# A change to a kernel

A Trainium2 kernel in Tile for eight cores. Each change is traced through the code before it is run; then its result is given, and at the end why.

## The inputs

From the reference program:

~~~python
kernel_name = 'mk_hybrid_d1_jaxref_r4_f88e99'
~~~

The reference program's inputs, by name, type and shape, before any split over the cores:

~~~text
L0_attn_a_x: bfloat16 [8, 1024, 256]
L0_attn_a_ln_w: bfloat16 [256]
L0_attn_a_ln_b: bfloat16 [256]
L0_attn_a_Wq: bfloat16 [256, 256]
L0_attn_a_Wk: bfloat16 [256, 256]
L0_attn_a_Wv: bfloat16 [256, 512]
L0_attn_a_Wg: bfloat16 [256, 512]
L0_attn_a_g_norm_w: bfloat16 [128]
L0_attn_a_Wo: bfloat16 [512, 256]
L0_attn_b_wq: bfloat16 [256, 256]
L0_attn_b_bq: bfloat16 [256]
L0_attn_b_wk: bfloat16 [256, 256]
L0_attn_b_bk: bfloat16 [256]
L0_attn_b_wv: bfloat16 [256, 256]
L0_attn_b_bv: bfloat16 [256]
L0_attn_b_wo: bfloat16 [256, 256]
L0_attn_b_bo: bfloat16 [256]
L0_attn_b_rel_bias: bfloat16 [32, 16]
L0_ffn_W_r: bfloat16 [256, 256]
L0_ffn_W_k: bfloat16 [256, 256]
L0_ffn_W_v: bfloat16 [256, 256]
L0_ffn_mu_r: bfloat16 [256]
L0_ffn_mu_k: bfloat16 [256]
~~~

## The kernel

This version passes the check below.

~~~python
import contextlib
import ml_dtypes
import numpy as np
import concourse.bass as bass
from concourse import mybir
from concourse.libnrt import PhysicalAddress
from concourse.replica_groups import (
    get_dma_mask_from_physical,
    logical_to_physical_core_id,
)
BF = mybir.dt.bfloat16
F32 = mybir.dt.float32
ACT = mybir.ActivationFunctionType
ALU = mybir.AluOpType
EPS = 1e-5
T, D, NB = 1024, 256, 8
bf16 = ml_dtypes.bfloat16
def input_shard_spec():
    return {"L0_attn_a_x": (("core_a", "core_b", "hbm"), None, None)}
def _tables():
    p = np.arange(128)
    t = np.arange(T)
    d = p % 64
    inv = 1.0 / 10000.0 ** (np.arange(0, 64, 2, dtype=np.float64) / 64)
    ang = t[None, :] * inv[d % 32][:, None]
    sign = np.where(d < 32, -1.0, 1.0)[:, None]
    cos, sin = np.cos(ang), np.sin(ang) * sign
    cs = np.zeros((128, NB, 2, 4, 128))
    for s in range(4):
        pair = s % 2
        h = 2 * pair + p // 64
        g = np.log(1.0 - 2.0 ** (-5.0 - h))[:, None] * (t[None, :] + 1)
        w = np.exp(g) * 64**-0.5 if s < 2 else np.exp(-g)
        cs[:, :, 0, s, :] = (cos * w).reshape(128, NB, 128)
        cs[:, :, 1, s, :] = (sin * w).reshape(128, NB, 128)
    ident = np.eye(128)
    flip = np.eye(128)[::-1]
    causal = (p[None, :] >= p[:, None]).astype(np.float64)
    same = (p[:, None] // 32 == p[None, :] // 32) * (p[:, None] % 32 < 16).astype(np.float64)
    pick = same * (p[:, None] % 32 < 16) * (p[None, :] % 32 == 16)
    ones = np.ones((128, 1))
    n = np.arange(384) - 127
    bucket = np.where(
        n < 16,
        np.maximum(n, 0),
        np.minimum(
            31,
            16
            + (
                np.log(np.maximum(n, 1).astype(np.float32) / np.float32(16))
                / np.float32(np.log(128 / 16))
                * np.float32(16)
            ).astype(np.int32),
        ),
    )
    oneh = np.zeros((128, 384 + 128))
    oneh[bucket, np.arange(384)] += 1.0
    oneh[31, :384] -= 1.0
    oneh[0, 384:] += 1.0
    oneh[31, 384:] -= 1.0
    const = np.concatenate([ident, causal, flip, same, pick, oneh, ones, np.ones((128, 4))], axis=1)
    return cs.astype(bf16), const.astype(bf16)
def kernel(tc, ins, outs):
    nc = tc.nc
    v, g, a, pe, sp = nc.vector, nc.gpsimd, nc.scalar, nc.tensor, nc.sync
    out = outs[0]
    cs_np, const_np = _tables()
    cs_d = nc.inline_tensor(cs_np.reshape(128, -1), name="rope_tab")
    const_d = nc.inline_tensor(const_np, name="const_tab")
    NC_ = const_np.shape[1]
    kc_d = nc.dram_tensor("standin_scratch", [4, 128], BF)
    toep_d = nc.dram_tensor("toep_scratch", [16, 384], BF)
    groups = [list(range(8))]
    with (
        tc.sbuf_pool(name="const", bufs=1) as cp,
        tc.sbuf_pool(name="state", bufs=1) as st,
        tc.sbuf_pool(name="ovl", bufs=1) as ov,
        tc.sbuf_pool(name="work", bufs=3) as wk,
        tc.sbuf_pool(name="probs", bufs=5) as pr,
        tc.psum_pool(name="pacc", bufs=1) as pacc,
    ):
        banks = contextlib.ExitStack()
        P = {
            "s": banks.enter_context(tc.psum_pool(name="psa", bufs=3)),
            "r": banks.enter_context(tc.psum_pool(name="pre", bufs=2)),
            "f": banks.enter_context(tc.psum_pool(name="pff", bufs=1)),
            "q": banks.enter_context(tc.psum_pool(name="pqq", bufs=1)),
        }
        x_all = st.tile([128, NB, D], BF, name="x_all")
        x_in = ins["L0_attn_a_x"][0].rearrange("(n p) d -> p n d", p=128)
        const = cp.tile([128, NC_], BF, name="const")
        cs = ov.tile([128, NB, 2, 4, 128], BF, name="cs", offset=16384)
        cs_src = cs_d[:].rearrange("p (n c s t) -> p n c s t", n=NB, c=2, s=4)
        def wload(name, kt, n, off=None):
            if off is None:
                t_ = cp.tile([128, kt, n], BF, name=name)
            else:
                t_ = ov.tile([128, kt, n], BF, name=name, offset=off)
            sp.dma_start(t_[:], ins[name].rearrange("(k p) n -> p k n", p=128))
            return t_
        vrow = ov.tile([16, 128], BF, name="vrow", offset=7168)
        brow = cp.tile([128, 4, 32], BF, name="brow")
        g.memset(brow[:], 0.0)
        relb = cp.tile([128, 16], BF, name="relb")
        g.memset(relb[:], 0.0)
        sp.dma_start(x_all[:, 0:2], x_in[:, 0:2])
        sp.dma_start(const[:, 0:256], const_d[:, 0:256])
        wq = wload("L0_attn_a_Wq", 2, 256)
        wk_ = wload("L0_attn_a_Wk", 2, 256)
        vecs = [("L0_attn_a_ln_w", 2), ("L0_attn_a_ln_b", 2), ("L0_ffn_mu_r", 2), ("L0_ffn_mu_k", 2), ("L0_attn_a_g_norm_w", 1)]
        row = 0
        for nm, k in vecs:
            sp.dma_start(vrow[row:row + k, :], ins[nm].rearrange("(k p) -> k p", p=128))
            row += k
        sp.dma_start(cs[:, 0], cs_src[:, 0])
        wv = wload("L0_attn_a_Wv", 2, 512)
        wg = wload("L0_attn_a_Wg", 2, 512)
        sp.dma_start(cs[:, 1], cs_src[:, 1])
        raw = {}
        def rload(i, nm):
            raw[nm] = wload(nm, 2, 256, off=1024 * i)
        sp.dma_start(const[:, 256:NC_], const_d[:, 256:NC_])
        sp.dma_start(relb[0:32, :], ins["L0_attn_b_rel_bias"][:, :])
        rload(0, "L0_ffn_W_r")
        rload(1, "L0_ffn_W_k")
        rload(2, "L0_ffn_W_v")
        wo_r = wload("L0_attn_a_Wo", 4, 256)
        rload(3, "L0_attn_b_wk")
        rload(4, "L0_attn_b_wq")
        for i, nm in enumerate(["L0_attn_b_bq", "L0_attn_b_bk"]):
            sp.dma_start(brow[4 * i:4 * i + 4, :, 0:16], ins[nm].rearrange("(g r i) -> g r i", g=4, r=4))
        sp.dma_start(brow[4:8, :, 16], const_d[4:8, 1153:1157])
        sp.dma_start(x_all[:, 2:8], x_in[:, 2:8])
        sp.dma_start(cs[:, 2:4], cs_src[:, 2:4])
        rload(5, "L0_attn_b_wv")
        bvb = cp.tile([128, 256], BF, name="bvb")
        bob = cp.tile([128, 256], BF, name="bob")
        sp.dma_start(bvb[:], ins["L0_attn_b_bv"][:].partition_broadcast(128))
        sp.dma_start(bob[:], ins["L0_attn_b_bo"][:].partition_broadcast(128))
        rload(6, "L0_attn_b_wo")
        sp.dma_start(cs[:, 4:8], cs_src[:, 4:8])
        ident = const[:, 0:128]
        causal = const[:, 128:256]
        flip = const[:, 256:384]
        same = const[:, 384:512]
        pick = const[:, 512:640]
        oneh = const[:, 640:1024]
        oneh0 = const[:, 1024:1152]
        onec = const[:, 1152:1153]
        wqr = cp.tile([128, 2, 256], BF, name="wqr")
        wkr = cp.tile([128, 2, 256], BF, name="wkr")
        for src, dst, cp_ in ((wq, wqr, a.copy), (wk_, wkr, g.tensor_copy)):
            sv = src[:].rearrange("p k (h e) -> p (k h) e", e=64)
            dv = dst[:].rearrange("p k (h e) -> p (k h) e", e=64)
            cp_(dv[:, :, 0:32], sv[:, :, 32:64])
            cp_(dv[:, :, 32:64], sv[:, :, 0:32])
        psw = pacc.tile([128, 16], BF, name="ps_vecs", tag="acc")
        pe.transpose(psw[:, 0:9], vrow[0:9, :], ident[0:9, 0:9])
        vf = cp.tile([128, 16], F32, name="vf")
        v.tensor_copy(vf[:, 0:9], psw[:, 0:9])
        lnwf, lnbf, gnwf = vf[:, 0:2], vf[:, 2:4], vf[:, 8:9]
        muf = vf[:, 4:8]
        nmuf = vf[:, 9:13]
        wo_s = wo_r
        bqk = cp.tile([128, 8], BF, name="bqk")
        def setup_scales():
            v.tensor_scalar(nmuf, muf, -1.0, 1.0, ALU.mult, ALU.add)
            v.tensor_scalar(wo_s[:], wo_r[:], gnwf, 0.5, ALU.mult, ALU.mult)
        def setup_bqk():
            ps = pacc.tile([128, 8], BF, name="ps_bqk", tag="acc")
            pe.transpose(ps[:], brow[0:8].rearrange("g r i -> g (r i)"), ident[0:8, 0:8])
            v.tensor_copy(bqk[:], ps[:])
        def wtrans(nm, key):
            ps = pacc.tile([128, 4, 128], BF, name="ps_tr", tag="acc")
            r_ = raw[nm]
            for kt in range(2):
                for dt_ in range(2):
                    pe.transpose(ps[:, kt * 2 + dt_, :], r_[:, dt_, kt * 128:kt * 128 + 128], ident)
            return ps
        def wplain(nm, scale=None):
            ps = wtrans(nm, nm)
            t_ = cp.tile([128, 2, 256], BF, name="T" + nm)
            src = ps[:].rearrange("p (k d) e -> p k (d e)", k=2)
            if scale is None:
                a.copy(t_[:], src)
            else:
                v.tensor_scalar(t_[:], src, scale, None, ALU.mult)
            return t_
        def wslot(nm):
            ps = wtrans(nm, nm)
            t_ = cp.tile([128, 2, 16, 32], BF, name="S" + nm)
            v.memset(t_[:].rearrange("p k h e -> p (k h e)").bitcast(F32), 0.0)
            a.copy(t_[:, :, :, 0:16], ps[:].rearrange("p (k d) (h e) -> p k (d h) e", k=2, e=16))
            return t_
        def setup_standin():
            sqw = wk.tile([128, 2, 512], BF, name="sqw", bufs=1)
            wf = W["bk"][:].rearrange("p k h e -> p k (h e)")
            a.activation(sqw[:], wf, ACT.Square)
            ps = pacc.tile([128, 4], F32, name="ps_kn", tag="acc")
            for gi in range(4):
                for kt in range(2):
                    pe.matmul(ps[:, gi:gi + 1], lhsT=sqw[:, kt, gi * 128:gi * 128 + 128], rhs=onec, start=(kt == 0), stop=(kt == 1))
            bsq = wk.tile([128, 4], F32, name="bsq", bufs=1)
            v.tensor_tensor(bsq[:], bqk[:, 4:8], bqk[:, 4:8], ALU.mult)
            nsq = wk.tile([128, 4], BF, name="nsq", bufs=1)
            v.tensor_tensor(nsq[:], ps[:], bsq[:], ALU.add)
            ps2 = pacc.tile([128, 4], F32, name="ps_kn2", tag="acc")
            pe.matmul(ps2[:], lhsT=same, rhs=nsq[:], start=True, stop=True)
            yield
            ks = wk.tile([128, 4], F32, name="ks", bufs=1)
            v.tensor_copy(ks[:], ps2[:])
            kr_ = wk.tile([128, 4], F32, name="krms", bufs=1)
            g.tensor_tensor(kr_[:], ks[:], phalf[:], ALU.pow)
            kb_ = wk.tile([128, 4], BF, name="krmsb", bufs=1)
            v.tensor_scalar(kb_[:], kr_[:], -2.3 / 3.19, None, ALU.mult)
            v.tensor_tensor(Wc[:], pick.unsqueeze(1).to_broadcast([128, 4, 128]), kb_[:].unsqueeze(2).to_broadcast([128, 4, 128]), ALU.mult)
            kcol = wk.tile([128, 4], BF, name="kcol", bufs=1)
            v.tensor_scalar(kcol[:], kr_[:], 1.15 / 3.19, None, ALU.mult)
            yield
            pst = pacc.tile([4, 128], BF, name="ps_kc", tag="acc")
            pe.transpose(pst[:], kcol[:], ident)
            krow = wk.tile([4, 128], BF, name="krow", bufs=1)
            v.tensor_copy(krow[:], pst[:])
            sp.dma_start(kc_d[:], krow[:])
            kbc = wk.tile([128, 16], BF, name="kbc", bufs=1)
            kcv = kc_d[:].rearrange("g (r i) -> (g r) i", i=32)[:, 0]
            sp.dma_start(kbc[:], kcv.partition_broadcast(128))
            wsum = wk.tile([128, 2, 16], F32, name="wsum", bufs=1)
            v.tensor_reduce(wsum[:], W["bq"][:, :, :, 0:16], axis=mybir.AxisListType.X, op=ALU.add)
            v.tensor_tensor(W["bq"][:, :, :, 16], wsum[:], kbc[:].unsqueeze(1).to_broadcast([128, 2, 16]), ALU.mult)
        def wshift(nm, m):
            ps = wtrans(nm, nm)
            ta = cp.tile([128, 2, 256], BF, name="A" + nm)
            tb_ = cp.tile([128, 2, 256], BF, name="B" + nm)
            src = ps[:].rearrange("p (k d) e -> p k (d e)", k=2)
            for kt in range(2):
                v.tensor_scalar(ta[:, kt], src[:, kt], muf[:, m * 2 + kt:m * 2 + kt + 1], None, ALU.mult)
                v.tensor_scalar(tb_[:, kt], src[:, kt], nmuf[:, m * 2 + kt:m * 2 + kt + 1], None, ALU.mult)
            return ta, tb_
        nhalf = cp.tile([128, 4], F32, name="nhalf")
        v.memset(nhalf[:], -0.5)
        phalf = cp.tile([128, 4], F32, name="phalf")
        v.memset(phalf[:], 0.5)
        Wc = cp.tile([128, 4, 128], BF, name="Wc")
        ET = cp.tile([128, 16, 2, 128], BF, name="ET")
        e0 = cp.tile([128, 16], BF, name="e0")
        def setup_bias():
            psv = pacc.tile([16, 384], F32, name="ps_vec", tag="acc")
            pe.matmul(psv[:], lhsT=relb[:], rhs=oneh, start=True, stop=True)
            vec = wk.tile([16, 384], BF, name="vec", bufs=1)
            a.activation(vec[:], psv[:], ACT.Exp)
            sp.dma_start(toep_d[:], vec[:])
            rev = ov.tile([128, 16, 256], BF, name="rev", offset=8192)
            td = toep_d[:]
            sp.dma_start(rev[:], bass.AP(tensor=td.tensor, offset=0, ap=[[1, 128], [384, 16], [1, 256]]))
            ps0 = pacc.tile([128, 16], F32, name="ps_e0", tag="acc")
            pe.matmul(ps0[:], lhsT=oneh0, rhs=relb[:], start=True, stop=True)
            a.activation(e0[:], ps0[:], ACT.Exp)
            return rev
        def flip_bias_():
            rev = W["rev"]
            for i in range(8):
                psf = pacc.tile([128, 2, 2, 128], F32, name="ps_flip", tag="acc")
                pe.matmul(psf[:].rearrange("p a b c -> p (a b c)"), lhsT=flip, rhs=rev[:, 2 * i:2 * i + 2, :].rearrange("p a b -> p (a b)"), start=True, stop=True)
                for j in range(2):
                    a.copy(ET[:, 2 * i:2 * i + 2, j, :], psf[:, :, 1 - j, :])
                yield
        xlT = [st.tile([128, 2, 1 + T], BF, name=f"xlT{i}") for i in range(2)]
        for t_ in xlT:
            g.memset(t_[:, :, 0:1], 0.0)
        KT = st.tile([128, 4, T], BF, name="KT")
        Qc = st.tile([128, 4, T], BF, name="Qc")
        Qr = [st.tile([128, 16, 128], BF, name=f"Qr{i}") for i in range(2)]
        for i, t_ in enumerate(Qr):
            (v if i % 2 else g).memset(t_[:].rearrange("p h t -> p (h t)").bitcast(F32), 0.0)
        accS = st.tile([128, NB, 272], F32, name="accS")
        Vp = st.tile([128, NB, 16, 17], BF, name="Vp")
        Vf = st.tile([128, NB, 16, 17], BF, name="Vf")
        S32 = st.tile([128, 2, 128], F32, name="S32")
        Sb = [st.tile([128, 2, 128], BF, name=f"Sb{i}") for i in range(2)]
        qm = [st.tile([128, 2, 2, 128], BF, name=f"qm{i}") for i in range(2)]
        for t_ in qm:
            g.memset(t_[:], 0.0)
        g.memset(Vp[:, :, :, 16:17], 1.0)
        yout = st.tile([128, NB, D], BF, name="yout")
        def ln_stats(src):
            st6 = wk.tile([128, 6], F32, name="st6")
            mv = wk.tile([128, 2], F32, name="mv")
            v.bn_stats(st6[:], src)
            v.bn_aggr(mv[:], st6[:])
            return mv
        def norm_T(src, k, pool):
            st6 = wk.tile([128, 2, 6], F32, name="st6p")
            mv = wk.tile([128, 2, 2], F32, name="mvp")
            for i in range(k):
                v.bn_stats(st6[:, i], src[:, i])
            for i in range(k):
                v.bn_aggr(mv[:, i], st6[:, i])
            ve = wk.tile([128, 2], F32, name="vep")
            r_ = wk.tile([128, 2], F32, name="rrp")
            v.tensor_scalar(ve[:, 0:k], mv[:, 0:k, 1], EPS, None, ALU.add)
            g.tensor_tensor(r_[:, 0:k], ve[:, 0:k], nhalf[:, 0:k], ALU.pow)
            xn = wk.tile([128, 2, 256], BF, name="xn", bufs=2)
            ps = P[pool].tile([128, 2, 2, 128], BF, name="ps_nT", tag="ps")
            for i in range(k):
                v.tensor_scalar(xn[:, i], src[:, i], mv[:, i, 0:1], r_[:, i:i + 1], ALU.subtract, ALU.mult)
                for kt in range(2):
                    pe.transpose(ps[:, kt, i, :], xn[:, i, kt * 128:kt * 128 + 128], ident)
            return ps
        x2b = st.tile([128, NB, D], F32, name="x2b")
        shift = st.tile([128, NB], F32, name="shift")
        def retention(n, x1):
            xt = x_all[:, n, :]
            early = n < 4
            mv = ln_stats(xt)
            ve = wk.tile([128, 2], F32, name="ve2")
            rr = wk.tile([128, 2], F32, name="rr2")
            v.tensor_scalar(ve[:, 0:1], mv[:, 1:2], EPS, None, ALU.add)
            v.tensor_scalar(ve[:, 1:2], mv[:, 1:2], 1.0 + EPS, EPS * EPS, ALU.mult, ALU.add)
            g.tensor_tensor(rr[:], ve[:], nhalf[:, 0:2], ALU.pow)
            nn = wk.tile([128, 256], BF, name="nn")
            v.tensor_scalar(nn[:], xt, mv[:, 0:1], rr[:, 1:2], ALU.subtract, ALU.mult)
            psn = P["r"].tile([128, 2, 128], BF, name="ps_nn", tag="ps")
            for kt in range(2):
                pe.transpose(psn[:, kt, :], nn[:, kt * 128:kt * 128 + 128], ident)
            r1 = wk.tile([128, 1], F32, name="r1")
            v.tensor_scalar(r1[:], rr[:, 0:1], 1.0, None, ALU.add)
            v.tensor_tensor(shift[:, n:n + 1], mv[:, 0:1], rr[:, 0:1], ALU.mult)
            nT = wk.tile([128, 2, 128], BF, name="nT")
            for kt in range(2):
                a.activation(nT[:, kt, :], psn[:, kt, :], ACT.Identity, bias=lnbf[:, kt:kt + 1], scale=lnwf[:, kt:kt + 1])
            yield
            rp = P["s" if early else "r"]
            tg_ = "s" if early else "ps"
            psq = rp.tile([128, 4, 128], F32, name="ps_q", tag=tg_)[:]
            psr = rp.tile([128, 4, 128], F32, name="ps_r", tag=tg_)[:]
            for ps, w0, w1 in ((psq, wq, wk_), (psr, wqr, wkr)):
                for s in range(4):
                    w = w0 if s < 2 else w1
                    for kt in range(2):
                        pe.matmul(ps[:, s, :], lhsT=w[:, kt, (s % 2) * 128:(s % 2) * 128 + 128], rhs=nT[:, kt, :], start=(kt == 0), stop=(kt == 1))
            rcs = wk.tile([128, 2, 4, 128], BF, name="rcs", bufs=2)
            rc, rs = rcs[:, 0], rcs[:, 1]
            if early:
                a.copy(rc, psq)
                a.copy(rs, psr)
                v.tensor_tensor(rcs[:], rcs[:], cs[:, n], ALU.mult)
            else:
                v.tensor_tensor(rc[:], psq, cs[:, n, 0], ALU.mult)
                v.tensor_tensor(rs[:], psr, cs[:, n, 1], ALU.mult)
            kT = wk.tile([128, 2, 128], BF, name="kT")
            v.tensor_tensor(kT[:], rc[:, 2:4], rs[:, 2:4], ALU.add)
            qmt = qm[n % 2]
            v.tensor_tensor(qmt[0:64, :, 0, :], rc[0:64, 0:2], rs[0:64, 0:2], ALU.add)
            v.tensor_tensor(qmt[64:128, :, 1, :], rc[64:128, 0:2], rs[64:128, 0:2], ALU.add)
            yield
            psv = rp.tile([128, 512], F32, name="ps_v", tag=tg_)[:]
            psg = rp.tile([128, 512], F32, name="ps_g", tag=tg_)[:]
            for kt in range(2):
                pe.matmul(psv, lhsT=nT[:, kt, :], rhs=wv[:, kt, :], start=(kt == 0), stop=(kt == 1))
            vb = wk.tile([128, 512], BF, name="vb")
            a.copy(vb[:], psv)
            for kt in range(2):
                pe.matmul(psg, lhsT=nT[:, kt, :], rhs=wg[:, kt, :], start=(kt == 0), stop=(kt == 1))
            tg = wk.tile([128, 512], BF, name="tg")
            a.activation(tg[:], psg, ACT.Tanh, scale=0.5)
            sg = tg
            v.scalar_tensor_tensor(sg[:], tg[:], 1.0, psg, ALU.add, ALU.mult)
            yield
            if n < NB - 1:
                psk = P["r"].tile([128, 2, 128], BF, name="ps_k", tag="ps")
                for pair in range(2):
                    pe.transpose(psk[:, pair, :], kT[:, pair, :], ident)
                kt_ = wk.tile([128, 2, 128], BF, name="ktok")
                v.tensor_copy(kt_[:], psk[:])
                psm = P["r"].tile([128, 2, 128], F32, name="ps_m", tag="ps")
                for h_ in range(4):
                    o_ = 64 * (h_ % 2)
                    pe.matmul(psm[o_:o_ + 64, h_ // 2, :], lhsT=kt_[:, h_ // 2, o_:o_ + 64], rhs=vb[:, h_ * 128:h_ * 128 + 128], start=True, stop=True)
                if n == 0:
                    v.tensor_copy(S32[:], psm[:])
                else:
                    v.tensor_tensor(S32[:], psm[:], S32[:], ALU.add)
                a.copy(Sb[(n + 1) % 2][:], S32[:])
            yield
            psa = P["r"].tile([128, 4, 128], F32, name="ps_a", tag="ps")
            for pair in range(2):
                pe.matmul(psa[:, 2 * pair:2 * pair + 2, :].rearrange("p a b -> p (a b)"), lhsT=kT[:, pair, :], rhs=qmt[:, pair].rearrange("p a b -> p (a b)"), start=True, stop=True)
            am = wk.tile([128, 4, 128], BF, name="am")
            v.tensor_tensor(am[:], psa[:], causal.unsqueeze(1).to_broadcast([128, 4, 128]), ALU.mult)
            pso = P["r"].tile([128, 4, 128], F32, name="ps_o", tag="ps")
            for h_ in range(4):
                pe.matmul(pso[:, h_, :], lhsT=am[:, h_, :], rhs=vb[:, h_ * 128:h_ * 128 + 128], start=True, stop=(n == 0))
                if n > 0:
                    pe.matmul(pso[:, h_, :], lhsT=qmt[:, h_ // 2, h_ % 2, :], rhs=Sb[n % 2][:, h_ // 2, :], start=False, stop=True)
            yield
            ss = wk.tile([128, 4], F32, name="ss")
            sq = wk.tile([128, 512], BF, name="sq", bufs=1)
            for h_ in range(4):
                a.activation(sq[:, h_ * 128:h_ * 128 + 128], pso[:, h_, :], ACT.Square, scale=128.0**-0.5, accum_out=ss[:, h_:h_ + 1])
            sse = wk.tile([128, 4], F32, name="sse")
            ro = wk.tile([128, 4], F32, name="ro")
            v.tensor_scalar(sse[:], ss[:], EPS, None, ALU.add)
            g.tensor_tensor(ro[:], sse[:], nhalf[:], ALU.pow)
            og = wk.tile([128, 4, 128], BF, name="og")
            v.tensor_tensor(og[:].rearrange("p a b -> p (a b)"), pso[:].rearrange("p a b -> p (a b)"), sg[:], ALU.mult)
            ogn = og
            g.tensor_tensor(ogn[:], og[:], ro[:].unsqueeze(2).to_broadcast([128, 4, 128]), ALU.mult)
            yield
            pst = P["r"].tile([128, 4, 128], BF, name="ps_ot", tag="ps")
            for h_ in range(4):
                pe.transpose(pst[:, h_, :], ogn[:, h_, :], ident)
            oT = wk.tile([128, 4, 128], BF, name="oT")
            (a.copy if early else v.tensor_copy)(oT[:], pst[:])
            yield
            psy = P["r"].tile([128, 256], F32, name="ps_y", tag="ps")
            for h_ in range(4):
                pe.matmul(psy[:], lhsT=oT[:, h_, :], rhs=wo_s[:, h_, :], start=(h_ == 0), stop=(h_ == 3))
            v.scalar_tensor_tensor(x1, xt, r1[:, 0:1], psy[:], ALU.mult, ALU.add)
            yield
        def ffn(n, k, xin, which, dst):
            ps = norm_T(xin, k, "f")
            xT = xlT[which]
            lo = n * 128
            v.tensor_copy(xT[:, :, 1 + lo:1 + lo + k * 128].rearrange("p a (b t) -> p a b t", t=128), ps[:, :, 0:k])
            yield
            psr = P["f"].tile([128, 2, 256], F32, name="ps_r", tag="ps")
            for i in range(k):
                for j, (w, o_) in enumerate(((W["ra"], 1), (W["rb"], 0))):
                    for kt in range(2):
                        b0 = lo + o_ + i * 128
                        pe.matmul(psr[:, i], lhsT=xT[:, kt, b0:b0 + 128], rhs=w[:, kt, :], start=(j == 0 and kt == 0), stop=(j == 1 and kt == 1))
            tr = wk.tile([128, 2, 256], BF, name="tr", bufs=2)
            a.activation(tr[:, 0:k], psr[:, 0:k], ACT.Tanh, scale=0.5)
            yield
            psk = P["f"].tile([128, 2, 256], F32, name="ps_fk", tag="ps")
            kr = wk.tile([128, 2, 256], BF, name="kr", bufs=2)
            kw = k * 128
            for dt_ in range(2):
                for j, (w, o_) in enumerate(((W["ka"], 1), (W["kb"], 0))):
                    for kt in range(2):
                        pe.matmul(psk[:, dt_, 0:kw], lhsT=w[:, kt, dt_ * 128:dt_ * 128 + 128], rhs=xT[:, kt, lo + o_:lo + o_ + kw], start=(j == 0 and kt == 0), stop=(j == 1 and kt == 1))
            a.activation(kr[:, :, 0:kw], psk[:, :, 0:kw], ACT.Relu)
            v.tensor_tensor(kr[:, :, 0:kw], kr[:, :, 0:kw], kr[:, :, 0:kw], ALU.mult)
            yield
            psv = P["f"].tile([128, 2, 256], F32, name="ps_fv", tag="ps")
            for i in range(k):
                for dt_ in range(2):
                    pe.matmul(psv[:, i], lhsT=kr[:, dt_, i * 128:i * 128 + 128], rhs=W["vt"][:, dt_, :], start=(dt_ == 0), stop=(dt_ == 1))
            y = wk.tile([128, 2, 256], F32, name="y", bufs=1)
            for i in range(k):
                v.scalar_tensor_tensor(y[:, i], tr[:, i], 1.0, psv[:, i], ALU.add, ALU.mult)
                g.tensor_tensor(dst[:, i], y[:, i], xin[:, i], ALU.add)
            yield
        def qkv(n, x2):
            ps = norm_T(x2[:], 2, "q")
            xT = wk.tile([128, 2, 256], BF, name="xbT", bufs=2)
            v.tensor_copy(xT[:], ps[:].rearrange("p a b t -> p a (b t)"))
            yield
            tok = slice(n * 128, n * 128 + 256)
            copy = a.copy if n < 4 else v.tensor_copy
            def bias(ps_, i, s, last):
                pe.matmul(ps_[:, s, :], lhsT=brow[:].rearrange("g r i -> g (r i)"), rhs=ident[:, i:i + 1].to_broadcast([128, 256]), start=False, stop=last, skip_group_check=True)
            def proj(ps_, w, half):
                for s in range(2):
                    sl = 2 * half + s
                    for kt in range(2):
                        pe.matmul(ps_[:, s, :], lhsT=w[:, kt, sl * 4:sl * 4 + 4, :].rearrange("p h e -> p (h e)"), rhs=xT[:, kt, :], start=(s == 0 and kt == 0), stop=False, skip_group_check=True)
            for half in range(2):
                h2 = slice(2 * half, 2 * half + 2)
                psk = P["q"].tile([128, 2, 256], F32, name="ps_bk", tag="ps")
                proj(psk, W["bk"], half)
                for s in range(2):
                    bias(psk, 4 + 2 * half + s, s, s == 1)
                copy(KT[:, h2, tok], psk[:])
                yield
                psq = P["q"].tile([128, 2, 256], F32, name="ps_bq", tag="ps")
                proj(psq, W["bq"], half)
                qa = wk.tile([128, 2, 256], BF, name="qa", bufs=2)
                a.activation(qa[:], psq[:], ACT.Relu)
                for s in range(2):
                    pe.matmul(psq[:, s, :], lhsT=Wc[:, 2 * half + s, :], rhs=qa[:, s, :], start=False, stop=False, skip_group_check=True)
                    bias(psq, 2 * half + s, s, s == 1)
                copy(Qc[:, h2, tok], psq[:])
                yield
            psv = P["q"].tile([128, 2, 256], F32, name="ps_bv", tag="ps")
            for i in range(2):
                for kt in range(2):
                    pe.matmul(psv[:, i], lhsT=xT[:, kt, i * 128:i * 128 + 128], rhs=W["bv"][:, kt, :], start=(kt == 0), stop=(kt == 1))
            for i in range(2):
                v.tensor_tensor(Vp[:, n + i, :, 0:16], psv[:, i].rearrange("p (h e) -> p h e", e=16), bvb[:].rearrange("p (h e) -> p h e", e=16), ALU.add)
                g.tensor_tensor(Vf[:, n + i], Vp[:, n + i], e0[:].unsqueeze(2).to_broadcast([128, 16, 17]), ALU.mult)
            yield
        nq = [0]
        def load_q(n):
            t_ = Qr[nq[0] % len(Qr)]
            nq[0] += 1
            tv = t_[:].rearrange("p (g r) t -> p g r t", r=4)
            for r in range(4):
                rs_ = slice(32 * r, 32 * r + 32)
                sp.dma_start(tv[rs_, :, r, :], Qc[rs_, :, n * 128:n * 128 + 128])
            return t_
        def wave(J):
            return [(q, [J] if q < 2 * J else list(range(J + 1))) for q in range(2 * J + 2)]
        def group(J, n, kps, hw):
            qt = load_q(n)
            todo = [(kp, hg) for kp in kps for hg in range(16 // hw)]
            acc = pacc.tile([128, 512], F32, name="acc")
            held = []
            def pv(kp, hg, p, first, last):
                for i in range(hw):
                    h_ = hw * hg + i
                    for k in range(2):
                        kb = 2 * kp + k
                        vv = Vf if kb > n else Vp
                        pe.matmul(acc[:, h_ * 17:h_ * 17 + 17], lhsT=p[:, i, k, :], rhs=vv[:, kb, h_, :], start=(first and i == 0 and k == 0), stop=(last and i == hw - 1 and k == 1), skip_group_check=True)
            for idx, (kp, hg) in enumerate(todo):
                s = P["s"].tile([128, hw, 2, 128], F32, name="s")
                for i in range(hw):
                    h_ = hw * hg + i
                    for k in range(2):
                        kb = 2 * kp + k
                        pe.matmul(s[:, i, k, :], lhsT=KT[:, h_ // 4, kb * 128:kb * 128 + 128], rhs=qt[:, h_, :], start=True, stop=True, skip_group_check=True)
                p = pr.tile([128, hw, 2, 128], BF, name="p")
                a.activation(p[:].rearrange("p a b c -> p (a b c)"), s[:].rearrange("p a b c -> p (a b c)"), ACT.Exp, scale=0.25)
                hs = slice(hw * hg, hw * hg + hw)
                if kp == n // 2 and n % 2 == 1:
                    v.tensor_tensor(p[:], p[:], ET[:, hs], ALU.mult)
                elif kp == n // 2:
                    v.tensor_tensor(p[:, :, 0, :], p[:, :, 0, :], ET[:, hs, 1, :], ALU.mult)
                elif n % 2 == 0 and kp == n // 2 - 1:
                    v.tensor_tensor(p[:, :, 1, :], p[:, :, 1, :], ET[:, hs, 0, :], ALU.mult)
                held.append((kp, hg, p, idx == 0))
                if len(held) > 2:
                    pv(*held.pop(0), False)
                yield
            while held:
                pv(*held.pop(0), not held)
            if n // 2 == J:
                v.tensor_copy(accS[:, n], acc[:, 0:272])
            else:
                v.tensor_tensor(accS[:, n], acc[:, 0:272], accS[:, n], ALU.add)
        def attn_out(n, x3):
            av = accS[:, n].rearrange("p (h e) -> p h e", e=17)
            rl = wk.tile([128, 16], F32, name="rl")
            v.reciprocal(rl[:], av[:, :, 16])
            an = wk.tile([128, 16, 16], BF, name="an")
            v.tensor_tensor(an[:], av[:, :, 0:16], rl[:].unsqueeze(2).to_broadcast([128, 16, 16]), ALU.mult)
            ps = P["f"].tile([128, 2, 128], BF, name="ps_aT", tag="ps")
            anf = an[:].rearrange("p h e -> p (h e)")
            for kt in range(2):
                pe.transpose(ps[:, kt, :], anf[:, kt * 128:kt * 128 + 128], ident)
            yield
            aT = wk.tile([128, 2, 128], BF, name="aT")
            v.tensor_copy(aT[:], ps[:])
            psy = P["f"].tile([128, 256], F32, name="ps_ay", tag="ps")
            for kt in range(2):
                pe.matmul(psy[:], lhsT=aT[:, kt, :], rhs=W["bo"][:, kt, :], start=(kt == 0), stop=(kt == 1))
            v.scalar_tensor_tensor(x3, psy[:], shift[:, n:n + 1], x2b[:, n, :], ALU.subtract, ALU.add)
            yield
        W = {}
        def prepare():
            setup_scales()
            W["rev"] = setup_bias()
            yield
            W["ra"], W["rb"] = wshift("L0_ffn_W_r", 0)
            yield
            W["ka"], W["kb"] = wshift("L0_ffn_W_k", 1)
            yield
            W["vt"] = wplain("L0_ffn_W_v", 0.5)
            yield
        def prepare2():
            W["bq"] = wslot("L0_attn_b_wq")
            yield
            W["bk"] = wslot("L0_attn_b_wk")
            setup_bqk()
            yield
            yield from setup_standin()
            W["bv"] = wplain("L0_attn_b_wv")
            yield
            W["bo"] = wplain("L0_attn_b_wo")
            yield
        x1s = {}
        def pair_tile(J, what):
            if (J, what) not in x1s:
                x1s[J, what] = wk.tile([128, 2, 256], F32, name=what, bufs=2)
            return x1s[J, what]
        def layer1(n):
            yield from retention(n, pair_tile(n // 2, "x1")[:, n % 2])
        def layer2(J):
            n = 2 * J
            x2 = pair_tile(J, "x2")[:]
            yield from ffn(n, 2, pair_tile(J, "x1")[:], 0, x2)
            g.tensor_tensor(x2b[:, n:n + 2, :], x2, bob[:].unsqueeze(1).to_broadcast([128, 2, 256]), ALU.add)
            yield
        def lockstep(x_, y_, lag):
            for _ in range(lag):
                next(x_, None)
                yield
            live = [x_, y_]
            while live:
                for f in list(live):
                    if next(f, live) is live:
                        live.remove(f)
                    yield
        def first(J):
            return lockstep(layer1(2 * J), layer1(2 * J + 1), 2)
        def attention(J):
            for q, kps in wave(J):
                yield from group(J, q, kps, 2)
        def tail(n):
            x3 = pair_tile(n // 2, "x3")
            yield from attn_out(n, x3[:, n % 2])
            if n >= 6:
                yield from ffn(n, 1, x3[:, n % 2:n % 2 + 1], 1, yout[:, n:n + 1, :])
            elif n % 2:
                yield from ffn(n - 1, 2, x3[:], 1, yout[:, n - 1:n + 1, :])
        def together(main, back, per):
            due = 0.0
            for _ in main:
                due += per
                while due >= 1.0:
                    due -= 1.0
                    next(back, None)
            for _ in back:
                pass
        def emit(streams):
            end, at = {}, [0.0] * len(streams)
            while any(streams):
                best = None
                for i, st_ in enumerate(streams):
                    if st_ and all(d in end for d in st_[0][1]):
                        t_ = max([at[i]] + [end[d] for d in st_[0][1]])
                        if best is None or t_ < best[0]:
                            best = (t_, i)
                t_, i = best
                name, _, gen, cost = streams[i][0]
                if next(gen, streams) is streams:
                    end[name] = t_
                    at[i] = t_
                    streams[i].pop(0)
                else:
                    at[i] = t_ + cost
        pairs = range(4)
        emit([
            [("R%d" % J, [], first(J), 1.0) for J in pairs],
            [("p1", [], prepare(), 3.0), ("p2", [], prepare2(), 0.5), ("x", ["R0"], flip_bias_(), 1.0)],
            [("F%d" % J, ["R%d" % J, "p1"], layer2(J), 1.7) for J in pairs],
            [("Q%d" % J, ["F%d" % J, "p2"], qkv(2 * J, pair_tile(J, "x2")), 2.2) for J in pairs],
            [("A%d" % J, ["Q%d" % J, "x"], attention(J), 0.5) for J in range(3)],
        ])
        banks.close()
        P["s"] = banks.enter_context(tc.psum_pool(name="psc", bufs=3))
        P["f"] = banks.enter_context(tc.psum_pool(name="ptl", bufs=1))
        recv = ov.tile([128, 8, NB, D], BF, name="recv", offset=0)
        PIECE = 2
        out_v = out.rearrange("b (n p) d -> b p n d", p=128)
        with tc.collective(replica_groups=groups, shared_outs=[recv[:]], sems=NB // PIECE) as cc:
            def send(n):
                n0 = n - PIECE + 1
                sp.dma_start(out_v[0, :, n0:n + 1], yout[:, n0:n + 1, :])
                sem = cc.sems[n // PIECE]
                for arm in tc.SwitchCoreId([mybir.EngineType.Pool, mybir.EngineType.SP], n=128):
                    rank = arm.logical % 8
                    if rank == 0:
                        total = 0
                        for r in range(1, 8):
                            src_phys = logical_to_physical_core_id(arm.logical + r, arm.node_id_4)
                            total += bin(get_dma_mask_from_physical(src_phys, arm.pa.phys)).count("1")
                        cc.wait_entry_barrier(synchronizes=[recv[:]])
                        cc.wait_inc(sem, total, acquire=[recv[:, :, n0:n + 1, :]])
                        for r in range(1, 8):
                            sp.dma_start(out_v[r, :, n0:n + 1], recv[:, r, n0:n + 1, :])
                    else:
                        dst_phys = logical_to_physical_core_id(arm.logical - rank, arm.node_id_4)
                        pa = PhysicalAddress.from_phys(dst_phys)
                        cc.remote_dma(recv[:, rank, n0:n + 1, :], yout[:, n0:n + 1, :], remote_sem=sem, pid=pa.pnc, routing_id=pa.rid, dma_engine_mask=get_dma_mask_from_physical(arm.pa.phys, dst_phys))
            def ending(n):
                yield from tail(n)
                if n % PIECE == PIECE - 1:
                    send(n)
            back = iter(())
            for q, kps in wave(3):
                together(group(3, q, kps, 4), back, 2.0 if len(kps) == 1 else 0.6)
                back = ending(q)
            for _ in back:
                pass
        banks.close()
~~~

## The check

Each version is built for the chip and then run in the instruction-level simulator with its race detector on. The run must end, and the outputs must be finite and agree with the reference within bounds. A version can fail by a data race, a semaphore race, a deadlock, NaN or inf, wrong values, a read of memory that it has not written, or a refusal by the build. The simulator fills memory that was never written with NaN and refuses most reads of bytes that still belong to an earlier tile. Tile gives a tile its slot at its first write; tiles of one tag take their slots in the order in which the code first writes them, while other ready work may be reordered; a deadlock over slots is found when the kernel is built.

## Change 1, to the kernel above

~~~diff
--- before.py
+++ after.py
@@ -13,6 +13,7 @@
 ACT = mybir.ActivationFunctionType
 ALU = mybir.AluOpType
 EPS = 1e-5
+L_MIN, L_MAX = 1e-30, 1e30
 T, D, NB = 1024, 256, 8
 bf16 = ml_dtypes.bfloat16
 def input_shard_spec():
@@ -70,6 +71,7 @@
     NC_ = const_np.shape[1]
     kc_d = nc.dram_tensor("standin_scratch", [4, 128], BF)
     toep_d = nc.dram_tensor("toep_scratch", [16, 384], BF)
+    blog_d = nc.dram_tensor("log_bias_scratch", [16, 384], F32)
     groups = [list(range(8))]
     with (
         tc.sbuf_pool(name="const", bufs=1) as cp,
@@ -244,18 +246,23 @@
         Wc = cp.tile([128, 4, 128], BF, name="Wc")
         ET = cp.tile([128, 16, 2, 128], BF, name="ET")
         e0 = cp.tile([128, 16], BF, name="e0")
+        blog0 = cp.tile([128, 16], F32, name="blog0")
         def setup_bias():
             psv = pacc.tile([16, 384], F32, name="ps_vec", tag="acc")
             pe.matmul(psv[:], lhsT=relb[:], rhs=oneh, start=True, stop=True)
             vec = wk.tile([16, 384], BF, name="vec", bufs=1)
             a.activation(vec[:], psv[:], ACT.Exp)
             sp.dma_start(toep_d[:], vec[:])
+            vlog = wk.tile([16, 384], F32, name="vlog", bufs=1)
+            a.copy(vlog[:], psv[:])
+            sp.dma_start(blog_d[:], vlog[:])
             rev = ov.tile([128, 16, 256], BF, name="rev", offset=8192)
             td = toep_d[:]
             sp.dma_start(rev[:], bass.AP(tensor=td.tensor, offset=0, ap=[[1, 128], [384, 16], [1, 256]]))
             ps0 = pacc.tile([128, 16], F32, name="ps_e0", tag="acc")
             pe.matmul(ps0[:], lhsT=oneh0, rhs=relb[:], start=True, stop=True)
             a.activation(e0[:], ps0[:], ACT.Exp)
+            v.tensor_copy(blog0[:], ps0[:])
             return rev
         def flip_bias_():
             rev = W["rev"]
@@ -655,34 +662,108 @@
         recv = ov.tile([128, 8, NB, D], BF, name="recv", offset=0)
         PIECE = 2
         out_v = out.rearrange("b (n p) d -> b p n d", p=128)
-        with tc.collective(replica_groups=groups, shared_outs=[recv[:]], sems=NB // PIECE) as cc:
-            def send(n):
-                n0 = n - PIECE + 1
-                sp.dma_start(out_v[0, :, n0:n + 1], yout[:, n0:n + 1, :])
-                sem = cc.sems[n // PIECE]
-                for arm in tc.SwitchCoreId([mybir.EngineType.Pool, mybir.EngineType.SP], n=128):
-                    rank = arm.logical % 8
-                    if rank == 0:
-                        total = 0
-                        for r in range(1, 8):
-                            src_phys = logical_to_physical_core_id(arm.logical + r, arm.node_id_4)
-                            total += bin(get_dma_mask_from_physical(src_phys, arm.pa.phys)).count("1")
-                        cc.wait_entry_barrier(synchronizes=[recv[:]])
-                        cc.wait_inc(sem, total, acquire=[recv[:, :, n0:n + 1, :]])
-                        for r in range(1, 8):
-                            sp.dma_start(out_v[r, :, n0:n + 1], recv[:, r, n0:n + 1, :])
-                    else:
-                        dst_phys = logical_to_physical_core_id(arm.logical - rank, arm.node_id_4)
-                        pa = PhysicalAddress.from_phys(dst_phys)
-                        cc.remote_dma(recv[:, rank, n0:n + 1, :], yout[:, n0:n + 1, :], remote_sem=sem, pid=pa.pnc, routing_id=pa.rid, dma_engine_mask=get_dma_mask_from_physical(arm.pa.phys, dst_phys))
+        def send(cc, n):
+            n0 = n - PIECE + 1
+            sp.dma_start(out_v[0, :, n0:n + 1], yout[:, n0:n + 1, :])
+            sem = cc.sems[n // PIECE]
+            for arm in tc.SwitchCoreId([mybir.EngineType.Pool, mybir.EngineType.SP], n=128):
+                rank = arm.logical % 8
+                if rank == 0:
+                    total = 0
+                    for r in range(1, 8):
+                        src_phys = logical_to_physical_core_id(arm.logical + r, arm.node_id_4)
+                        total += bin(get_dma_mask_from_physical(src_phys, arm.pa.phys)).count("1")
+                    cc.wait_entry_barrier(synchronizes=[recv[:]])
+                    cc.wait_inc(sem, total, acquire=[recv[:, :, n0:n + 1, :]])
+                    for r in range(1, 8):
+                        sp.dma_start(out_v[r, :, n0:n + 1], recv[:, r, n0:n + 1, :])
+                else:
+                    dst_phys = logical_to_physical_core_id(arm.logical - rank, arm.node_id_4)
+                    pa = PhysicalAddress.from_phys(dst_phys)
+                    cc.remote_dma(recv[:, rank, n0:n + 1, :], yout[:, n0:n + 1, :], remote_sem=sem, pid=pa.pnc, routing_id=pa.rid, dma_engine_mask=get_dma_mask_from_physical(arm.pa.phys, dst_phys))
+        fine_here = st.tile([128, 16], BF, name="fine_here")
+        fine_all = st.tile([128, 8, 16], BF, name="fine_all")
+        verdict = st.tile([128, 1], mybir.dt.int32, name="verdict")
+        def judge():
+            lv = accS[:].rearrange("p n (h e) -> p n h e", e=17)[:, :, :, 16]
+            ok = wk.tile([128, NB, 16], F32, name="ok", bufs=1)
+            v.tensor_scalar(ok[:], lv, L_MIN, None, ALU.is_ge)
+            v.scalar_tensor_tensor(ok[:], lv, L_MAX, ok[:], ALU.is_le, ALU.mult)
+            okr = wk.tile([128, 1], BF, name="okr", bufs=1)
+            v.tensor_reduce(okr[:], ok[:], axis=mybir.AxisListType.XY, op=ALU.min)
+            ps = P["f"].tile([128, 1], F32, name="ps_ok", tag="ps")
+            pe.matmul(ps[:], lhsT=onec.to_broadcast([128, 128]), rhs=okr[:], start=True, stop=True)
+            v.tensor_copy(fine_here[:], ps[:].to_broadcast([128, 16]))
+        with tc.collective(replica_groups=groups, shared_outs=[recv[:], fine_all[:]], sems=NB // PIECE + 1) as cc:
             def ending(n):
                 yield from tail(n)
                 if n % PIECE == PIECE - 1:
-                    send(n)
+                    send(cc, n)
             back = iter(())
             for q, kps in wave(3):
                 together(group(3, q, kps, 4), back, 2.0 if len(kps) == 1 else 0.6)
                 back = ending(q)
+            judge()
+            told = cc.remote_dma_broadcast_einops(fine_all[:], fine_here[:], remote_sem=cc.sems[NB // PIECE], repeat="R p f -> S p R f")
             for _ in back:
                 pass
+            cc.wait_inc(cc.sems[NB // PIECE], told, acquire=[fine_all[:]])
+        low = wk.tile([128, 1], F32, name="low", bufs=1)
+        v.tensor_reduce(low[:], fine_all[:], axis=mybir.AxisListType.XY, op=ALU.min)
+        v.tensor_scalar(verdict[:], low[:], 127.5, None, ALU.is_ge)
+        fine = nc.values_load(verdict[0:1, 0:1], min_val=0, max_val=1)
         banks.close()
+        def exact(n, sp_, tp_, ap_):
+            qt = load_q(n)
+            bt = blog_d[:]
+            for h_ in range(16):
+                ps = sp_.tile([128, T], F32, name="ps_x")
+                for i in range(2):
+                    pe.matmul(ps[:, 512 * i:512 * i + 512], lhsT=qt[:, h_, :], rhs=KT[:, h_ // 4, 512 * i:512 * i + 512], start=True, stop=True)
+                log_b = pr.tile([128, 2, 128], F32, name="log_b", tag="p")
+                for j in range(2):
+                    sp.dma_start(log_b[:, j, :], bass.AP(tensor=bt.tensor, offset=384 * h_ + 127 + 128 * (1 - j), ap=[[1, 128], [-1, 128]]))
+                sc, ms = [], ex.tile([128, 3], F32, name="ms")
+                for i in range(2):
+                    c_ = pr.tile([128, 4, 128], F32, name="sc", tag="p")
+                    sc.append(c_)
+                    for b in range(4):
+                        kb = 4 * i + b
+                        src = ps[:, 128 * kb:128 * kb + 128]
+                        if kb in (n - 1, n):
+                            v.scalar_tensor_tensor(c_[:, b, :], src, 0.25, log_b[:, kb - n + 1, :], ALU.mult, ALU.add)
+                        elif kb < n:
+                            v.tensor_scalar(c_[:, b, :], src, 0.25, None, ALU.mult)
+                        else:
+                            v.tensor_scalar(c_[:, b, :], src, 0.25, blog0[:, h_:h_ + 1], ALU.mult, ALU.add)
+                    v.tensor_reduce(ms[:, i:i + 1], c_[:], axis=mybir.AxisListType.XY, op=ALU.max)
+                v.tensor_tensor(ms[:, 2:3], ms[:, 0:1], ms[:, 1:2], ALU.max)
+                v.tensor_scalar(ms[:, 2:3], ms[:, 2:3], -1.0, None, ALU.mult)
+                p = pr.tile([128, NB, 128], BF, name="px", tag="p")
+                for i in range(2):
+                    a.activation(p[:, 4 * i:4 * i + 4, :], sc[i][:], ACT.Exp, bias=ms[:, 2:3])
+                pt = tp_.tile([128, NB, 128], BF, name="ps_xt")
+                for kb in range(NB):
+                    pe.transpose(pt[:, kb, :], p[:, kb, :], ident)
+                pT = pr.tile([128, NB, 128], BF, name="pT", tag="p")
+                v.tensor_copy(pT[:], pt[:])
+                acc = ap_.tile([128, 17], F32, name="ps_xa")
+                for kb in range(NB):
+                    pe.matmul(acc[:], lhsT=pT[:, kb, :], rhs=Vp[:, kb, h_, :], start=(kb == 0), stop=(kb == NB - 1))
+                v.tensor_copy(accS[:, n, h_ * 17:h_ * 17 + 17], acc[:])
+        with tc.If(fine < 1):
+            with (
+                tc.sbuf_pool(name="exact", bufs=1) as ex,
+                tc.psum_pool(name="px", bufs=1) as sp_,
+                tc.psum_pool(name="pxt", bufs=1) as tp_,
+                tc.psum_pool(name="pxa", bufs=1) as ap_,
+                tc.psum_pool(name="pxf", bufs=1) as pf_,
+            ):
+                P["f"] = pf_
+                with tc.collective(replica_groups=groups, shared_outs=[recv[:]], sems=NB // PIECE) as cc:
+                    for n in range(NB):
+                        exact(n, sp_, tp_, ap_)
+                        for _ in tail(n):
+                            pass
+                        if n % PIECE == PIECE - 1:
+                            send(cc, n)
~~~

### Trace

1. Hunks in order.
 - Constants `L_MIN, L_MAX`.
 - `blog_d`: DRAM, [16, 384] F32.
 - `blog0`: const pool, [128, 16] F32, 64 B per partition.
 - `setup_bias`: adds `vlog` (1536 B, bufs=1), a ScalarE copy of `psv`, a store to `blog_d`, and a copy of `ps0` to `blog0`.
 - `send` now takes `cc` and moves out of the collective.
 - `fine_here`, `fine_all`, `verdict` and `judge()` are new. `judge` takes a PSUM tile of `P["f"]`, tag "ps".
 - The collective gets a fifth semaphore and a second shared output, plus a broadcast and a wait.
 - `low`, `verdict` and `values_load` follow, then `banks.close()`.
 - `exact` is new: PSUM tiles `ps_x`, `ps_xt`, `ps_xa`; `pr` tiles under tag "p"; `ms` in a new pool.
 - `tc.If(fine < 1)` holds a second collective which, for n = 0..7, runs `exact` and `tail(n)`, and `send` when `n % PIECE == PIECE - 1`.

2. `setup_bias`. `psv` has two ScalarE readers, the Exp and the copy, both traced before `ps0` takes the single "acc" slot. `ps0` gains a VectorE reader next to the Exp on the same bank; Tile serialises two engines on one bank within a tensor. `vlog` is written whole by `a.copy(vlog[:], psv[:])` before its store. `blog0` is written here before any use. Nothing is wrong in this hunk.

3. Does `log_b` index the table correctly? `ps_x` has queries on partitions (`lhsT=qt[:, h_, :]`) and keys on the free axis. Table column c holds distance c - 127.
 - For kb = n, j = 1: column 127 + p - t, distance p - t.
 - For kb = n - 1, j = 0: column 255 + p - t, distance 128 + p - t.
 - The extremes are 0 and 382, inside 384.
 For n = 0, only j = 1 is used. Blocks kb > n take `blog0` (bucket 0 minus bucket 31), as `Vf` does in the normal path, and blocks kb < n - 1 take zero. The step of -1 makes single-element descriptors: 16384 per DMA, 1024 per engine over 16 engines, below the 65,535 limit that the Trainium skill's DMA page gives. The numbers agree.

4. Tag "p" in `pr`, bufs=5. `group(..., 4)` already makes 4*2*128*2 = 2048 B tiles. `log_b` is 1024 B; the two `sc`, `px` and `pT` are 2048 B each. One head uses five tiles, and the next head's `log_b` takes the slot of the previous `log_b`, whose last reader is an earlier VectorE add. There is neither growth nor a cycle.

5. PSUM in the branch: `ps_x` is 4096 B, two banks; each half's matmul writes 512 fp32, exactly one bank. `ps_xt` is 2048 B, one bank; `ps_xa` one; `pxf` one; `pacc` one. The total is 6 of 8, since `banks.close()` ends "psc" and "ptl" first. VectorE reads one PSUM tensor per instruction: `src` from PSUM, `log_b` from SBUF. Legal.

6. `judge`. It is traced after the loop, so all eight `accS[:, n]` have been written by `group(3, q, ...)`. The test gives 1 or 0, and the matmul with ones sums 128 partitions, giving 128, exact in bf16. `verdict` compares against 127.5. `okr` is a bf16 minimum, which rounds nothing for 0 and 1. `ps_ok` comes between the `ps` tiles of `ending(6)`, drained by `together`, and of `ending(7)`, not yet started, so its slot turns over normally. Every core receives all eight flags, so the branch choice is common.

7. Second call of `tail(n)`. It begins `x3 = pair_tile(n // 2, "x3")`. `pair_tile` reads: `if (J, what) not in x1s: x1s[J, what] = wk.tile([128, 2, 256], F32, name=what, bufs=2)`. `x1s` is one dictionary for the whole kernel and the diff does not clear it. Does the branch therefore get fresh tiles? Trace of the first pass:
 - `ending(0)` creates x3[0].
 - `ending(2)` creates x3[1].
 - `ending(4)` creates x3[2].
 - `ending(6)` creates x3[3].
 In the branch, n = 0 finds key (0, "x3") and gets the first-pass tile back; likewise 1, 2 and 3. No new tile is made.

8. What that does to the two slots of x3. A tile's release depends on all of its accessors. Before the change, x3[0]'s last accessors were in `ffn(0, 2, x3[:], ...)` of `ending(1)`, so its slot was free for x3[2] in `ending(4)`. Now x3[0] is also written by `attn_out` and read by `ffn` in the `If`, and so is x3[1]. Slots: x3[0] takes one, x3[1] the other; neither can be released before the `If` has run. x3[2]'s first write, `v.scalar_tensor_tensor(x3, psy[:], ...)` in `attn_out(4)`, then has no slot.

9. Could the `If` be scheduled ahead of x3[2], breaking the cycle? The `If` is one discrete unit. It contains `tail(4)`, which writes x3[2] itself and so follows the first-pass write and reads. It also overwrites `accS[:, 4]`, which the first `attn_out(4)` reads, and `yout[:, 4:6]`. Hence the `If` waits for first-pass `tail(4)`, which waits for a slot that only the end of the `If` frees. The cycle is in the traced instructions, independent of the value of `fine`: even when the branch would not be taken, allocation must account for it.

10. Remaining places, briefly. `yout`, `accS`, `Vp` and `KT` are single `st` tiles, and `Qr` and `xlT` are two `st` tiles each, none of them made anew over a tag's slots, so reuse is ordinary. `rl`, `an`, `aT`, `y` and `st6p` are made afresh on each call. `x2b` and `shift` are persistent. `recv` is reused by the second collective with its own barrier; the lines of the collective library are not printed.

11. Weighing. Arithmetic, banks, and tag "p" hold up. The slot cycle on "x3" (four tiles, two slots, the first two kept alive into the branch) is certain on every schedule and is met while building, before any simulation. A use-after-release refusal would be the other reading, but releases that depend on all accessors point to a deadlock over slots. The forecast is a deadlock found at build.

Verdict before the run: it deadlocks (chance of passing: 4 in 100).

### Result

The version deadlocked.

~~~text
concourse.bass_interp.DeadlockException: Deadlock detected!
Tile ps_aT_4662 (needed by I-4663, InstMatmult from kernel.py::559) is waiting for a slot of tag 'ps' of pool 'ptl' (bufs=1); all of that tag's slots are held by ps_ay_4561.
Tile x3_4551 (needed by I-4564, InstTensorScalarPtr from kernel.py::566) is waiting for a slot of tag 'x3' (without tag= or offset=, a tile's tag is its name) of pool 'work' (bufs=2); all of that tag's slots are held by x3_3549, x3_4050.
If the tiles on a line above must be live at the same time, raise bufs= for their tag or give some of them another tag.
Core 0, ins I-4664, InstMatmult from kernel.py::559 deadlocked waiting for instruction I-4663, InstMatmult from kernel.py::559 to start in instruction I-4664
Core 0, ins I-4704, InstTensorCopy from kernel.py::562 deadlocked waiting for instruction I-4664, InstMatmult from kernel.py::559 to complete in instruction I-4704
Core 0, ins I-4704, InstTensorCopy from kernel.py::562 deadlocked waiting for instruction I-4663, InstMatmult from kernel.py::559 to complete in instruction I-4704
Core 0, ins I-4706, InstMatmult from kernel.py::565 deadlocked waiting for instruction I-4704, InstTensorCopy from kernel.py::562 to complete in instruction I-4706
Core 0, ins I-4706, InstMatmult from kernel.py::565 deadlocked waiting for instruction I-4663, InstMatmult from kernel.py::559 to start in instruction I-4706
Core 0, ins I-4707, InstMatmult from kernel.py::565 deadlocked waiting for instruction I-4704, InstTensorCopy from kernel.py::562 to complete in instruction I-4707
Core 0, ins I-4707, InstMatmult from kernel.py::565 deadlocked waiting for instruction I-4663, InstMatmult from kernel.py::559 to start in instruction I-4707
Core 0, ins I-4707, InstMatmult from kernel.py::565 deadlocked waiting for instruction I-4706, InstMatmult from kernel.py::565 to start in instruction I-4707
[cut]
~~~

## Trying a fix

Steps 7 to 9 found this fault: x3_4551 is the third pair's tile, written by I-4564 at line 566, and x3_3549 and x3_4050 are the first two, held into the `If` by `x1s`. ps_aT_4662 waits behind ps_ay_4561, which I-4564 reads. The branch needs fresh tiles.

~~~diff
--- before.py
+++ after.py
@@ -761,4 +761,5 @@
             ):
                 P["f"] = pf_
+                x1s.clear()
                 with tc.collective(replica_groups=groups, shared_outs=[recv[:]], sems=NB // PIECE) as cc:
                     for n in range(NB):
~~~

With the dictionary emptied, `pair_tile` makes four new x3 tiles in the branch. The first-pass tiles end with `ending(1)`, `ending(3)`, `ending(6)` and `ending(7)`, so two slots turn over, and no byte of space is added. The deadlock over "x3" and "ps" should go. The remaining risk lies in what it hid: the flag broadcast, its wait, and a second collective on `recv` inside the `If`, whose library lines are not printed. Chance of passing: 72 in 100.

The patched version passed the check.

The pass confirms that fresh x3 tiles in the branch remove the slot cycle; it was not run on a chip and does not show that the run entered the `If`. The patch cures the fault for the check and gives up nothing: the "x1" and "x2" keys, also cleared, are not used again. The forecast's "`ending(6)`" is wrong: `ffn(n - 1, 2, ...)` in `ending(5)` is the last use of x3[2].

## Why change 1 failed

The rule that decides the case is Tile's: a slot is freed only after all accessors of its tile, in program text that includes the body of an `If`, whether or not the branch is taken. The line of the message on x3_4551 shows its effect. Before the change `tail` ran once per n, so x3[0] ended with `ending(1)` and two slots sufficed for four tiles.

On a chip. The build stops while the instructions are being ordered, so no program exists and nothing reaches a chip.

The trace in hindsight. The forecast of a deadlock at build was right, by the right cause. Steps 7 to 9 decided it, and they hold. The message also settles step 11's doubt between a deadlock and a use-after-release refusal.

Recounted: 16384 elements over 16 engines is 1024 each; columns 0 to 382; five "p" tiles per head; 2 + 1 + 1 + 1 + 1 = 6 PSUM banks.

Step 10 left the collective library open as unprinted. The pass of the patched version shows that the second collective builds, but nothing printed says whether the run entered the `If`, so it does not show that collective at work. The 'ptl' wait in the message is a consequence that the trace did not mention.

To carry over. When a helper that caches tiles in a Python dictionary is called again in a later block, check whether it returns old tiles of a rotated tag: the reuse extends their lives, so count the tiles alive up to that block against `bufs`.
